# A change to a kernel

A Trainium2 kernel in raw Bass. Each change is traced through the code before it is run; then its result is given, and at the end why.

## The kernel

This version passes the check below. Parts that the changes do not touch are left out, as marked.

~~~python
import concourse.bass as bass
from concourse import mybir
from contextlib import ExitStack
class Stage:
    def __init__(self, sem, per):
        self.sem, self.per = sem, per
    def at(self, b, k):
        return b * self.per + (k + 1)
def mamba_moe_retention(nc: bass.Bass, x, w_bf, w_dt, vec_bf, w_f, vec_f, ffn_bias, w1, w2, out):
    fp32 = mybir.dt.float32
    bf16 = mybir.dt.bfloat16
    i32 = mybir.dt.int32
    ALU = mybir.AluOpType
    ACT = mybir.ActivationFunctionType
    AX = mybir.AxisListType
    P = 128
    B, L, M = x.shape
    T = L // P
    C = 512
    H = L // C
    TC = C // P
    ND = 2
    N = 16
    TAPS = 4
    PAD = TAPS - 1
    R = w_dt.shape[0]
    E, _, F = w1.shape
    NF = F // P
    CAP = B * L // E
    S = H * N
    EPS = 1e-5
    FAR = 65536.0
    x_v = x.rearrange("b (t p) m -> b p t m", p=P)
    out_v = out.rearrange("b (h t p) m -> b h p t m", p=P, h=H)
    slot_x = nc.dram_tensor("slot_x", (E * CAP, M), fp32, kind="Internal").ap()
    slot_y = nc.dram_tensor("slot_y", (E * CAP, M), fp32, kind="Internal").ap()
    x1_d = nc.dram_tensor("x1_d", (B, P, T * M), fp32, kind="Internal").ap()
    slot_d = nc.dram_tensor("slot_d", (B, P, T), i32, kind="Internal").ap()
    gate_d = nc.dram_tensor("gate_d", (B, P, T), fp32, kind="Internal").ap()
    ctx = ExitStack()
    with ctx:
        def sb(name, shape, dt=fp32):
            return ctx.enter_context(nc.sbuf_tensor(name, shape, dt))
        def sem(name):
            return ctx.enter_context(nc.semaphore(name))
        stages = {}
        def stage(engine, name, per):
            s = Stage(sem(name), per)
            stages.setdefault(engine, []).append(s)
            return s
# ... lines 51 to 65 left out
        wq, wv, wo, wg_, wffT, aux1, aux2 = [wf[:, i * M:(i + 1) * M] for i in range(7)]
        w_gate = wf[:, 7 * M:7 * M + E]
        vecf = sb("vecf", [P, 3])
        lam, ln_g, ln_b = [vecf[:, i:i + 1] for i in range(3)]
        ffb = sb("ffb", [P, M])
        ffp = sb("ffp", [P, M])
        ffm = sb("ffm", [P, M])
        lam_row = sb("lam_row", [P, C])
        ident = sb("ident", [P, P])
        identb = sb("identb", [P, P], bf16)
        onesf = sb("onesf", [P, P])
# ... lines 77 to 85 left out
        X = sb("X", [P, T, M])
        st = sb("st", [P, T, 6])
        mv = sb("mv", [P, T, 2])
        ve = sb("ve", [P, T])
        rstd = sb("rstd", [P, T])
# ... lines 91 to 98 left out
        dtu = sb("dtu", [P, ND, L])
        sp_a = sb("sp_a", [P, ND, C])
        sp_l = sb("sp_l", [P, ND, C])
# ... lines 102 to 109 left out
        x1 = sb("x1", [P, T, M])
        xn1 = sb("xn1", [P, T, M])
# ... lines 112 to 115 left out
        r_sm = sb("r_sm", [P, T])
        gate = sb("gate", [P, T])
# ... lines 118 to 125 left out
        slot_f = sb("slot_f", [P, T])
        slot = sb("slot", [P, T], i32)
# ... lines 128 to 133 left out
        g_x1 = X
        g_y = x1
        x2 = xn1
        xn2T = xn1T
        state = dbu[:, 0, :, :]
        ret = dbu[:, 1, :, :]
        sgate = hs[:, 0, :, :]
        retn = hs[:, 1, :, :]
        retT = hc[:, 0, :, :]
        y4 = hc[:, 1, :, :]
        x3 = sb("x3", [P, T, M])
        xn = sb("xn", [P, T, M])
        xn3T = sp_a
        ffs = sp_l
        fft = sp_r
        res = dtu[:, :, 0:C]
        slot2 = sb("slot2", [P, T], i32)
        gate2 = sb("gate2", [P, T])
        st2 = sb("st2", [P, T, 6])
        mv2 = sb("mv2", [P, T, 2])
        ve2 = sb("ve2", [P, T])
        rstd2 = sb("rstd2", [P, T])
        bank = [ctx.enter_context(nc.psum_tensor(f"bank{i}", [P, C], fp32)) for i in range(8)]
# ... lines 157 to 161 left out
        x1_out, route_out, scattered = sem("x1_out"), sem("route_out"), sem("scattered")
# ... lines 163 to 166 left out
        l2_in, gathered, out_done = sem("l2_in"), sem("gathered"), sem("out_done")
        dve_fence, pool_fence, sp_fence = sem("dve_fence"), sem("pool_fence"), sem("sp_fence")
        c_pool, c_dve, c_act, c_pe, g_zero = sem("c_pool"), sem("c_dve"), sem("c_act"), sem("c_pe"), sem("g_zero")
# ... lines 170 to 184 left out
        x1d, stat1, aggr1, nrm1 = [stage("dve", n, k) for n, k in
                                   (("x1d", H), ("stat1", T), ("aggr1", T), ("nrm1", T))]
        eps2, rs2 = stage("pool", "eps2", 1), stage("pool", "rs2", 1)
        te1, exd = stage("act", "te1", H), stage("act", "exd", 1)
        route = stage("dve", "route", 18)
        etr, eup, edn = [stage("pe", n, k) for n, k in (("etr", 2), ("eup", 2 * NF), ("edn", 2))]
        ete, erl, eod = stage("dve", "ete", 2), stage("act", "erl", 2 * NF), stage("dve", "eod", 2)
        x2d, stat2, aggr2, nrm2, yst, yag, ynr = [
            stage("dve", n, T) for n in ("x2d", "stat2", "aggr2", "nrm2", "yst", "yag", "ynr")]
        stat3, aggr3, nrm3 = [stage("dve", n, T) for n in ("stat3", "aggr3", "nrm3")]
        retd, stated, y4d, x3d, ffd, resd = [
            stage("dve", n, H) for n in ("retd", "stated", "y4d", "x3d", "ffd", "resd")]
        eps3, rs3, eps4, rs4, eps5, rs5 = [
            stage("pool", n, H) for n in ("eps3", "rs3", "eps4", "rs4", "eps5", "rs5")]
        tr2, qvg, trY, trN, oP, tr3, ffP = [
            stage("pe", n, H) for n in ("tr2", "qvg", "trY", "trN", "oP", "tr3", "ffP")]
        te2, sgd, aff, te3, fft_d = [stage("act", n, H) for n in ("te2", "sgd", "aff", "te3", "fft_d")]
        N_POOL, N_DVE = 13, 1 + 1 + ND * TAPS + 5
        block = ctx.enter_context(nc.Block())
        def credit(eng, engine):
            for s in stages[engine]:
                eng.sem_inc(s.sem, 1)
        def wait(eng, s, b, k):
            eng.wait_ge(s.sem, s.at(b, k))
        def fence(eng, own):
            eng.sem_inc(own, 1)
        @block.sync
        def _(sp):
            sp.dma_start(vbf[:, :], vec_bf).then_inc(vbf_in, 16)
            sp.dma_start(wbf[:, :], w_bf).then_inc(wbf_in, 16)
            sp.dma_start(wdt[:, :], w_dt).then_inc(wdt_in, 16)
            with sp.Fori(0, B) as b:
                wait(sp, x1d, b, 0)
                fence(sp, sp_fence)
                sp.dma_start(X[:, :, :], x_v[bass.ds(b, 1)].squeeze(0)).then_inc(x_in, 16)
                sp.wait_ge(x_in, b * 16 + 16)
                fence(sp, sp_fence)
                wait(sp, x1d, b, H)
                fence(sp, sp_fence)
                sp.dma_start(x1_d[bass.ds(b, 1)].squeeze(0), x1[:, :, :].rearrange("p t m -> p (t m)")).then_inc(x1_out, 16)
                wait(sp, route, b, 18)
                fence(sp, sp_fence)
                sp.dma_start(slot_d[bass.ds(b, 1)].squeeze(0), slot[:, :]).then_inc(route_out, 16)
                sp.dma_start(gate_d[bass.ds(b, 1)].squeeze(0), gate[:, :]).then_inc(route_out, 16)
                sp.wait_ge(x1_out, b * 16 + 16)
                fence(sp, sp_fence)
                sp.wait_ge(route_out, b * 32 + 32)
                fence(sp, sp_fence)
            sp.wait_ge(scattered, 16 * B * T)
            with sp.Fori(0, E // 2) as e:
                for k in range(2):
                    wait(sp, eup, e, NF * k)
                    fence(sp, sp_fence)
                    sp.dma_start(ew1[:, k, :], w1[bass.ds(2 * e + k, 1)].squeeze(0)).then_inc(w1_in[k], 16)
                    wait(sp, etr, e, k)
                    fence(sp, sp_fence)
                    sp.dma_start(ex[:, k, :].rearrange("p (t m) -> p t m", t=TC),
                                 slot_x[bass.ds((2 * e + k) * CAP, CAP), :].rearrange("(t p) m -> p t m", p=P)).then_inc(ex_in[k], 16)
                    wait(sp, edn, e, k)
                    fence(sp, sp_fence)
                    sp.dma_start(ew2[:, k, :].rearrange("p (f m) -> p f m", f=NF),
                                 w2[bass.ds(2 * e + k, 1)].squeeze(0).rearrange("(f p) m -> p f m", p=P)).then_inc(w2_in[k], 16)
                for k in range(2):
                    wait(sp, eod, e, k + 1)
                    fence(sp, sp_fence)
                    sp.dma_start(slot_y[bass.ds((2 * e + k) * CAP, CAP), :].rearrange("(t p) m -> p t m", p=P),
                                 eo[:, k, :].rearrange("p (t m) -> p t m", t=TC)).then_inc(eo_out[k], 16)
                for k in range(2):
                    sp.wait_ge(eo_out[k], e * 16 + 16)
                    fence(sp, sp_fence)
            with sp.Fori(0, B) as b:
                wait(sp, x2d, b, 0)
                fence(sp, sp_fence)
                sp.dma_start(g_x1[:, :, :].rearrange("p t m -> p (t m)"), x1_d[bass.ds(b, 1)].squeeze(0)).then_inc(l2_in, 16)
                sp.dma_start(slot2[:, :], slot_d[bass.ds(b, 1)].squeeze(0)).then_inc(l2_in, 16)
                sp.dma_start(gate2[:, :], gate_d[bass.ds(b, 1)].squeeze(0)).then_inc(l2_in, 16)
                sp.wait_ge(l2_in, b * 48 + 48)
                fence(sp, sp_fence)
                for h in range(H):
                    wait(sp, resd, b, h + 1)
                    fence(sp, sp_fence)
                    sp.dma_start(out_v[bass.ds(b, 1), h].squeeze(0), res[:, h, :].rearrange("p (t m) -> p t m", t=TC)).then_inc(out_done, 16)
                    sp.wait_ge(out_done, b * (16 * H) + 16 * (h + 1))
                    fence(sp, sp_fence)
            sp.wait_ge(out_done, 16 * B * H)
        @block.gpsimd
        def _(pool):
            credit(pool, "pool")
            pool.memset(identb[:, :], 0.0).then_inc(c_pool, 1)
            pool.memset(ident[:, :], 0.0).then_inc(c_pool, 1)
            pool.memset(sel[:, :, :], 0.0).then_inc(c_pool, 1)
            pool.memset(tri[:, :], 0.0).then_inc(c_pool, 1)
            pool.memset(half_neg[:, :], -0.5).then_inc(c_pool, 1)
# ... lines 278 to 293 left out
            def inv_sqrt(vin, vtmp, vout, s_var, k_var, s_eps, s_out, b, k, cols):
                wait(pool, s_var, b, k_var)
                fence(pool, pool_fence)
                pool.tensor_scalar(vtmp, vin, EPS, None, ALU.add).then_inc(s_eps.sem, 1)
                wait(pool, s_eps, b, k + 1)
                pool.tensor_tensor(vout, vtmp, half_neg[:, 0:cols], ALU.pow).then_inc(s_out.sem, 1)
            with pool.Fori(0, B) as b:
# ... lines 301 to 315 left out
                for t in range(T):
                    pool.indirect_dma_start(slot_x, bass.IndirectOffsetOnAxis(slot[:, t:t + 1], 0), xn1[:, t, :], None,
                                            bounds_check=E * CAP - 1, oob_is_err=False).then_inc(scattered, 16)
                pool.wait_ge(scattered, b * (16 * T) + 16 * T)
            for k in range(2):
                pool.wait_ge(eo_out[k], 16 * (E // 2))
            with pool.Fori(0, B) as b:
                wait(pool, x2d, b, 0)
                fence(pool, pool_fence)
                pool.memset(g_y[:, :, :], 0.0).then_inc(g_zero, 1)
                pool.wait_ge(g_zero, b + 1)
                pool.wait_ge(l2_in, b * 48 + 48)
                fence(pool, pool_fence)
                for t in range(T):
                    pool.indirect_dma_start(g_y[:, t, :], None, slot_y, bass.IndirectOffsetOnAxis(slot2[:, t:t + 1], 0),
                                            bounds_check=E * CAP - 1, oob_is_err=False).then_inc(gathered, 16)
                for h in range(H):
                    ts = slice(h * TC, (h + 1) * TC)
                    inv_sqrt(mv2[:, ts, 1], ve2[:, ts], rstd2[:, ts], aggr2, TC * (h + 1), eps3, rs3, b, h, TC)
                    inv_sqrt(mv2[:, ts, 1], ve2[:, ts], rstd2[:, ts], yag, TC * (h + 1), eps4, rs4, b, h, TC)
                    inv_sqrt(mv2[:, ts, 1], ve2[:, ts], rstd2[:, ts], aggr3, TC * (h + 1), eps5, rs5, b, h, TC)
        @block.scalar
        def _(act):
            credit(act, "act")
            act.dma_start(wf[:, :], w_f).then_inc(wf_in, 16)
            act.dma_start(vecf[:, :], vec_f).then_inc(vecf_in, 16)
            act.dma_start(ffb[:, :], ffn_bias).then_inc(ffb_in, 16)
            act.wait_ge(c_dve, 1)
            act.dma_start(slot_x.rearrange("(t p) m -> p t m", p=P),
# ... lines 345 to 398 left out
            with act.Fori(0, B) as b:
                for h in range(H):
                    cs = slice(h * C, (h + 1) * C)
                    wait(act, tr2, b, h + 1)
                    act.activation(xn2T[:, cs], bank[0][:, :], ACT.Copy).then_inc(te2.sem, 1)
                    wait(act, qvg, b, h + 1)
                    act.activation(sgate[:, h, :], bank[3][:, :], ACT.Silu).then_inc(sgd.sem, 1)
                    wait(act, trN, b, h + 1)
                    act.activation(retT[:, h, :], bank[5][:, :], ACT.Identity, bias=ln_b, scale=ln_g).then_inc(aff.sem, 1)
                    wait(act, tr3, b, h + 1)
                    act.activation(xn3T[:, h, :], bank[0][:, :], ACT.Copy).then_inc(te3.sem, 1)
                    wait(act, ffd, b, h + 1)
                    act.activation(fft[:, h, :], ffs[:, h, :], ACT.Tanh).then_inc(fft_d.sem, 1)
        @block.vector
        def _(dve):
            credit(dve, "dve")
            dve.memset(zrow[:, :], 0.0).then_inc(c_dve, 1)
            dve.wait_ge(vbf_in, 16)
            dve.tensor_copy(vf[:, :], vbf[:, :]).then_inc(c_dve, 1)
            dve.wait_ge(c_dve, 2)
            dve.wait_ge(c_pool, N_POOL)
# ... lines 420 to 428 left out
            def layer_norm(src, stv, mvv, rsv, dst, ks, s_st, s_ag, s_rs, rs_k, s_nr, b, k0):
                n = len(ks)
                for t in ks:
                    dve.bn_stats(stv[:, t, :], src(t)).then_inc(s_st.sem, 1)
                wait(dve, s_st, b, k0 + n)
                fence(dve, dve_fence)
                for t in ks:
                    dve.bn_aggr(mvv[:, t, :], stv[:, t, :]).then_inc(s_ag.sem, 1)
                wait(dve, s_ag, b, k0 + n)
                wait(dve, s_rs, b, rs_k)
                for t in ks:
                    dve.tensor_scalar(dst(t), src(t), mvv[:, t, 0:1], rsv[:, t:t + 1], ALU.subtract, ALU.mult).then_inc(s_nr.sem, 1)
            with dve.Fori(0, B) as b:
# ... lines 442 to 467 left out
                for s in range(S):
# ... lines 469 to 486 left out
                    if n == N - 1:
                        for d in range(ND):
# ... lines 489 to 494 left out
                            dve.tensor_tensor(yg[:, d, h * C:(h + 1) * C], y1[:, d, :], sz[:, d, h * C:(h + 1) * C],
                                              ALU.mult).then_inc(ygd.sem, 1)
                for h in range(H):
                    wait(dve, outp, b, h + 1)
                    dve.tensor_tensor(x1[:, h * TC:(h + 1) * TC, :], X[:, h * TC:(h + 1) * TC, :],
                                      bank[6 + h][:, :].rearrange("p (t m) -> p t m", t=TC), ALU.add).then_inc(x1d.sem, 1)
                wait(dve, x1d, b, H)
                layer_norm(lambda t: x1[:, t, :], st, mv, rstd, lambda t: xn1[:, t, :], range(T),
                           stat1, aggr1, rs2, 1, nrm1, b, 0)
                q = [0]
                def step(ins):
                    ins.then_inc(route.sem, 1)
                    q[0] += 1
                    wait(dve, route, b, q[0])
                def over_e(v):
                    return v.unsqueeze(2).to_broadcast([P, T, E])
# ... lines 511 to 521 left out
                step(dve.reciprocal(gate[:, :], r_sm[:, :]))
# ... lines 523 to 534 left out
                step(dve.tensor_tensor(loc[:, :, :], loc[:, :, :], mask[:, :, :], ALU.mult))
                dve.reduce_sum(slot_f[:, :], te(loc[:, :, :]), AX.X).then_inc(c_dve, 1)
                dve.wait_ge(c_dve, b + (N_DVE + 1))
                step(dve.tensor_copy(slot[:, :], slot_f[:, :]))
            with dve.Fori(0, E // 2) as e:
# ... lines 540 to 547 left out
            dve.tensor_scalar(lam_row[:, :], onesf[:, 0:1].to_broadcast([P, C]), lam, None, ALU.mult).then_inc(c_dve, 1)
            dve.wait_ge(c_pe, 1)
            dve.tensor_copy(ffp[:, :], bank[0][:, 0:M]).then_inc(c_dve, 1)
            dve.wait_ge(c_pe, 2)
            dve.tensor_copy(ffm[:, :], bank[1][:, 0:M]).then_inc(c_dve, 1)
            dve.wait_ge(c_dve, N_DVE + B + 3)
            with dve.Fori(0, B) as b:
                dve.wait_ge(gathered, b * (16 * T) + 16 * T)
                dve.wait_ge(l2_in, b * 48 + 48)
                for t in range(T):
                    dve.scalar_tensor_tensor(x2[:, t, :], g_y[:, t, :], gate2[:, t:t + 1], g_x1[:, t, :],
                                             ALU.mult, ALU.add).then_inc(x2d.sem, 1)
                wait(dve, x2d, b, T)
                for h in range(H):
                    ks = range(h * TC, (h + 1) * TC)
                    t4 = lambda v: v.rearrange("p (t m) -> p t m", t=TC)
                    layer_norm(lambda t: x2[:, t, :], st2, mv2, rstd2, lambda t: xn[:, t, :], ks,
                               stat2, aggr2, rs3, h + 1, nrm2, b, h * TC)
                    wait(dve, qvg, b, h + 1)
                    dve.tensor_tensor_scan(state[:, h, :], lam_row[:, :], bank[1][:, :],
                                           0.0 if h == 0 else state[:, h - 1, C - 1:C], ALU.mult, ALU.add).then_inc(stated.sem, 1)
                    wait(dve, stated, b, h + 1)
                    dve.tensor_tensor(ret[:, h, :], state[:, h, :], bank[2][:, :], ALU.mult).then_inc(retd.sem, 1)
                    wait(dve, trY, b, h + 1)
                    layer_norm(lambda t: bank[4][:, (t % TC) * M:(t % TC + 1) * M], st2, mv2, rstd2,
                               lambda t: retn[:, h, (t % TC) * M:(t % TC + 1) * M], ks,
                               yst, yag, rs4, h + 1, ynr, b, h * TC)
                    wait(dve, aff, b, h + 1)
                    wait(dve, sgd, b, h + 1)
                    dve.tensor_tensor(y4[:, h, :], retT[:, h, :], sgate[:, h, :], ALU.mult).then_inc(y4d.sem, 1)
                    wait(dve, oP, b, h + 1)
                    dve.tensor_tensor(x3[:, h * TC:(h + 1) * TC, :], x2[:, h * TC:(h + 1) * TC, :], t4(bank[6][:, :]), ALU.add).then_inc(x3d.sem, 1)
                    wait(dve, x3d, b, h + 1)
                    layer_norm(lambda t: x3[:, t, :], st2, mv2, rstd2, lambda t: xn[:, t, :], ks,
                               stat3, aggr3, rs5, h + 1, nrm3, b, h * TC)
                    wait(dve, ffP, b, h + 1)
                    dve.tensor_tensor(t4(ffs[:, h, :]), t4(bank[7][:, :]), ffb[:, :].unsqueeze(1).to_broadcast([P, TC, M]), ALU.add).then_inc(ffd.sem, 1)
                    wait(dve, fft_d, b, h + 1)
                    dve.tensor_tensor(t4(res[:, h, :]), x3[:, h * TC:(h + 1) * TC, :], t4(fft[:, h, :]), ALU.add).then_inc(resd.sem, 1)
        @block.tensor
        def _(pe):
            credit(pe, "pe")
            pe.wait_ge(c_pool, N_POOL)
            pe.wait_ge(wbf_in, 16)
            pe.wait_ge(wdt_in, 16)
# ... lines 593 to 631 left out
                def row(bk, j, h):
                    return pe.matmul(bank[bk][:, :], sel[:, j, :], bct[:, h * C:(h + 1) * C], start=True, stop=True)
# ... lines 634 to 695 left out
            wait(pe, eod, E // 2 - 1, 2)
            pe.matmul(bank[0][:, 0:M], aux1, wffT, start=True, stop=True).then_inc(c_pe, 1)
            pe.wait_ge(c_dve, N_DVE + B + 2)
            pe.matmul(bank[1][:, 0:M], ffp[:, :], aux2, start=True, stop=True).then_inc(c_pe, 1)
            pe.wait_ge(c_dve, N_DVE + B + 3)
            with pe.Fori(0, B) as b:
                for h in range(H):
                    cs = slice(h * C, (h + 1) * C)
                    wait(pe, nrm2, b, TC * (h + 1))
                    wait(pe, te3, b, h)
                    for t in range(TC):
                        last = pe.transpose(bank[0][:, t * P:(t + 1) * P], xn[:, h * TC + t, :], ident[:, :])
                    last.then_inc(tr2.sem, 1)
                    wait(pe, te2, b, h + 1)
                    wait(pe, retd, b, h)
                    pe.matmul(bank[1][:, :], wv, xn2T[:, cs], start=True, stop=True)
                    pe.matmul(bank[2][:, :], wq, xn2T[:, cs], start=True, stop=True)
                    wait(pe, sgd, b, h)
                    pe.matmul(bank[3][:, :], wg_, xn2T[:, cs], start=True, stop=True).then_inc(qvg.sem, 1)
                    wait(pe, retd, b, h + 1)
                    for t in range(TC):
                        last = pe.transpose(bank[4][:, t * P:(t + 1) * P], ret[:, h, t * P:(t + 1) * P], ident[:, :])
                    last.then_inc(trY.sem, 1)
                    wait(pe, ynr, b, TC * (h + 1))
                    for t in range(TC):
                        last = pe.transpose(bank[5][:, t * P:(t + 1) * P], retn[:, h, t * M:(t + 1) * M], ident[:, :])
                    last.then_inc(trN.sem, 1)
                    wait(pe, y4d, b, h + 1)
                    for t in range(TC):
                        last = pe.matmul(bank[6][:, t * M:(t + 1) * M], y4[:, h, t * P:(t + 1) * P], wo, start=True, stop=True)
                    last.then_inc(oP.sem, 1)
                    wait(pe, nrm3, b, TC * (h + 1))
                    for t in range(TC):
                        last = pe.transpose(bank[0][:, t * P:(t + 1) * P], xn[:, h * TC + t, :], ident[:, :])
                    last.then_inc(tr3.sem, 1)
                    wait(pe, te3, b, h + 1)
                    for t in range(TC):
                        last = pe.matmul(bank[7][:, t * M:(t + 1) * M], xn3T[:, h, t * P:(t + 1) * P], ffm[:, :], start=True, stop=True)
                    last.then_inc(ffP.sem, 1)
def kernel(**inputs):
# ... lines 736 to 740 left out
    P = 128
    def by_part(v):
        d = v.shape[0] // P
        return v.reshape(d, P, -1).transpose(1, 0, 2).reshape(P, -1)
    arrays = {
# ... lines 746 to 753 left out
        "ffn_bias": np.tile(a["L1_ffn_bias"][None, :], (P, 1)),
# ... lines 755 to 759 left out
    args = [nc.dram_tensor(k, v.shape, mb.dt.from_np(v.dtype), kind="ExternalInput").ap() for k, v in arrays.items()]
    out = nc.dram_tensor("out", a["L0_attn_x"].shape, mb.dt.float32, kind="ExternalOutput").ap()
# ... lines 762 to 764 left out
~~~

## The check

Each version is built for the chip and then run in the instruction-level simulator with its race detector on. The run must end, and the outputs must be finite and agree with the reference within bounds. A version can fail by a data race, a semaphore race, a deadlock, NaN or inf, wrong values, a read of memory that it has not written, or a refusal by the build. The simulator fills memory that was never written with NaN and refuses most reads of bytes that still belong to an earlier tile.

## Change 1, to the kernel above

~~~diff
--- before.py
+++ after.py
@@ -34,9 +34,6 @@
     out_v = out.rearrange("b (h t p) m -> b h p t m", p=P, h=H)
     slot_x = nc.dram_tensor("slot_x", (E * CAP, M), fp32, kind="Internal").ap()
     slot_y = nc.dram_tensor("slot_y", (E * CAP, M), fp32, kind="Internal").ap()
-    x1_d = nc.dram_tensor("x1_d", (B, P, T * M), fp32, kind="Internal").ap()
-    slot_d = nc.dram_tensor("slot_d", (B, P, T), i32, kind="Internal").ap()
-    gate_d = nc.dram_tensor("gate_d", (B, P, T), fp32, kind="Internal").ap()
     ctx = ExitStack()
     with ctx:
         def sb(name, shape, dt=fp32):
@@ -67,7 +64,7 @@
         w_gate = wf[:, 7 * M:7 * M + E]
         vecf = sb("vecf", [P, 3])
         lam, ln_g, ln_b = [vecf[:, i:i + 1] for i in range(3)]
-        ffb = sb("ffb", [P, M])
+        ffb = sb("ffb", [1, C])
         ffp = sb("ffp", [P, M])
         ffm = sb("ffm", [P, M])
         lam_row = sb("lam_row", [P, C])
@@ -107,14 +104,15 @@
         carry = sb("carry", [P, N, ND])
         y1 = sb("y1", [P, ND, C], bf16)
         yg = sb("yg", [P, ND, L], bf16)
-        x1 = sb("x1", [P, T, M])
+        xa = sb("xa", [P, B * T, M])
+        slot_all = sb("slot_all", [P, B * T], i32)
+        gate_all = sb("gate_all", [P, B * T])
         xn1 = sb("xn1", [P, T, M])
         xn1T = sb("xn1T", [P, L])
         r_mx = sb("r_mx", [P, T])
         r_sh = sb("r_sh", [P, T, E])
         r_ex = sb("r_ex", [P, T, E])
         r_sm = sb("r_sm", [P, T])
-        gate = sb("gate", [P, T])
         r_pr = sb("r_pr", [P, T, E])
         r_pm = sb("r_pm", [P, T])
         mask = sb("mask", [P, E, T], bf16)
@@ -131,9 +129,7 @@
         exT = sb("exT", [P, 2, C])
         eh = sb("eh", [P, NF, C])
         eo = sb("eo", [P, 2, TC * M])
-        g_x1 = X
-        g_y = x1
-        x2 = xn1
+        g_y = X
         xn2T = xn1T
         state = dbu[:, 0, :, :]
         ret = dbu[:, 1, :, :]
@@ -141,32 +137,31 @@
         retn = hs[:, 1, :, :]
         retT = hc[:, 0, :, :]
         y4 = hc[:, 1, :, :]
-        x3 = sb("x3", [P, T, M])
-        xn = sb("xn", [P, T, M])
+        x3 = dtu[:, :, :].rearrange("p d (t m) -> p (d t) m", m=M)
+        xn2 = xn1
+        xn3 = sb("xn3", [P, T, M])
         xn3T = sp_a
-        ffs = sp_l
         fft = sp_r
-        res = dtu[:, :, 0:C]
+        res = sp_l
         slot2 = sb("slot2", [P, T], i32)
-        gate2 = sb("gate2", [P, T])
-        st2 = sb("st2", [P, T, 6])
-        mv2 = sb("mv2", [P, T, 2])
-        ve2 = sb("ve2", [P, T])
-        rstd2 = sb("rstd2", [P, T])
+        ln_a, ln_y, ln_f = [[sb(f"{v}_{n}", shape) for v, shape in
+                             (("st", [P, T, 6]), ("mv", [P, T, 2]), ("ve", [P, T]), ("rs", [P, T]))]
+                            for n in ("a", "y", "f")]
         bank = [ctx.enter_context(nc.psum_tensor(f"bank{i}", [P, C], fp32)) for i in range(8)]
         bank2b = bank[2][:, :].bitcast(bf16)
         wbf_in, wdt_in, vbf_in, wf_in, vecf_in, ffb_in = [
             sem(n) for n in ("wbf_in", "wdt_in", "vbf_in", "wf_in", "vecf_in", "ffb_in")]
         x_in = sem("x_in")
         slots_zeroed = sem("slots_zeroed")
-        x1_out, route_out, scattered = sem("x1_out"), sem("route_out"), sem("scattered")
+        scattered = sem("scattered")
         w1_in = [sem("w1_in0"), sem("w1_in1")]
         w2_in = [sem("w2_in0"), sem("w2_in1")]
         ex_in = [sem("ex_in0"), sem("ex_in1")]
         eo_out = [sem("eo_out0"), sem("eo_out1")]
-        l2_in, gathered, out_done = sem("l2_in"), sem("gathered"), sem("out_done")
+        gathered = [sem("gathered0"), sem("gathered1")]
+        out_done = [sem("out_done0"), sem("out_done1")]
         dve_fence, pool_fence, sp_fence = sem("dve_fence"), sem("pool_fence"), sem("sp_fence")
-        c_pool, c_dve, c_act, c_pe, g_zero = sem("c_pool"), sem("c_dve"), sem("c_act"), sem("c_pe"), sem("g_zero")
+        c_pool, c_dve, c_act, c_pe, g_zero = sem("c_pool"), sem("c_dve"), sem("c_act"), sem("c_pe"), sem("c_pool2")
         stat, aggr, nrm = stage("dve", "stat", T), stage("dve", "aggr", T), stage("dve", "nrm", T)
         eps1, rs1 = stage("pool", "eps1", 1), stage("pool", "rs1", 1)
         xtr, inp, conv, xpr, dtp = [stage("pe", n, k) for n, k in
@@ -186,19 +181,19 @@
                                    (("x1d", H), ("stat1", T), ("aggr1", T), ("nrm1", T))]
         eps2, rs2 = stage("pool", "eps2", 1), stage("pool", "rs2", 1)
         te1, exd = stage("act", "te1", H), stage("act", "exd", 1)
-        route = stage("dve", "route", 18)
+        route, slotd = stage("dve", "route", 18), stage("dve", "slotd", 1)
         etr, eup, edn = [stage("pe", n, k) for n, k in (("etr", 2), ("eup", 2 * NF), ("edn", 2))]
         ete, erl, eod = stage("dve", "ete", 2), stage("act", "erl", 2 * NF), stage("dve", "eod", 2)
-        x2d, stat2, aggr2, nrm2, yst, yag, ynr = [
-            stage("dve", n, T) for n in ("x2d", "stat2", "aggr2", "nrm2", "yst", "yag", "ynr")]
-        stat3, aggr3, nrm3 = [stage("dve", n, T) for n in ("stat3", "aggr3", "nrm3")]
-        retd, stated, y4d, x3d, ffd, resd = [
-            stage("dve", n, H) for n in ("retd", "stated", "y4d", "x3d", "ffd", "resd")]
-        eps3, rs3, eps4, rs4, eps5, rs5 = [
-            stage("pool", n, H) for n in ("eps3", "rs3", "eps4", "rs4", "eps5", "rs5")]
-        tr2, qvg, trY, trN, oP, tr3, ffP = [
-            stage("pe", n, H) for n in ("tr2", "qvg", "trY", "trN", "oP", "tr3", "ffP")]
-        te2, sgd, aff, te3, fft_d = [stage("act", n, H) for n in ("te2", "sgd", "aff", "te3", "fft_d")]
+        x2d, stat2, aggr2, nrm2, yst, yag, ynr, stat3, aggr3, nrm3 = [
+            stage("dve", n, T) for n in ("x2d", "stat2", "aggr2", "nrm2", "yst", "yag", "ynr", "stat3", "aggr3", "nrm3")]
+        retd, stated, y4d, x3d = [stage("dve", n, H) for n in ("retd", "stated", "y4d", "x3d")]
+        eps3, rs3, eps4, rs4, eps5, rs5, resd = [
+            stage("pool", n, H) for n in ("eps3", "rs3", "eps4", "rs4", "eps5", "rs5", "resd")]
+        gprep = stage("pool", "gprep", 2)
+        tr2, vq, gp, trY, trN, oP, tr3, ffP = [
+            stage("pe", n, H) for n in ("tr2", "vq", "gp", "trY", "trN", "oP", "tr3", "ffP")]
+        te2, sgd, aff, te3, fftd = [stage("act", n, H) for n in ("te2", "sgd", "aff", "te3", "fftd")]
+        sent = stage("sp", "sent", 1)
         N_POOL, N_DVE = 13, 1 + 1 + ND * TAPS + 5
         block = ctx.enter_context(nc.Block())
         def credit(eng, engine):
@@ -210,6 +205,7 @@
             eng.sem_inc(own, 1)
         @block.sync
         def _(sp):
+            credit(sp, "sp")
             sp.dma_start(vbf[:, :], vec_bf).then_inc(vbf_in, 16)
             sp.dma_start(wbf[:, :], w_bf).then_inc(wbf_in, 16)
             sp.dma_start(wdt[:, :], w_dt).then_inc(wdt_in, 16)
@@ -218,17 +214,6 @@
                 fence(sp, sp_fence)
                 sp.dma_start(X[:, :, :], x_v[bass.ds(b, 1)].squeeze(0)).then_inc(x_in, 16)
                 sp.wait_ge(x_in, b * 16 + 16)
-                fence(sp, sp_fence)
-                wait(sp, x1d, b, H)
-                fence(sp, sp_fence)
-                sp.dma_start(x1_d[bass.ds(b, 1)].squeeze(0), x1[:, :, :].rearrange("p t m -> p (t m)")).then_inc(x1_out, 16)
-                wait(sp, route, b, 18)
-                fence(sp, sp_fence)
-                sp.dma_start(slot_d[bass.ds(b, 1)].squeeze(0), slot[:, :]).then_inc(route_out, 16)
-                sp.dma_start(gate_d[bass.ds(b, 1)].squeeze(0), gate[:, :]).then_inc(route_out, 16)
-                sp.wait_ge(x1_out, b * 16 + 16)
-                fence(sp, sp_fence)
-                sp.wait_ge(route_out, b * 32 + 32)
                 fence(sp, sp_fence)
             sp.wait_ge(scattered, 16 * B * T)
             with sp.Fori(0, E // 2) as e:
@@ -253,20 +238,13 @@
                     sp.wait_ge(eo_out[k], e * 16 + 16)
                     fence(sp, sp_fence)
             with sp.Fori(0, B) as b:
-                wait(sp, x2d, b, 0)
-                fence(sp, sp_fence)
-                sp.dma_start(g_x1[:, :, :].rearrange("p t m -> p (t m)"), x1_d[bass.ds(b, 1)].squeeze(0)).then_inc(l2_in, 16)
-                sp.dma_start(slot2[:, :], slot_d[bass.ds(b, 1)].squeeze(0)).then_inc(l2_in, 16)
-                sp.dma_start(gate2[:, :], gate_d[bass.ds(b, 1)].squeeze(0)).then_inc(l2_in, 16)
-                sp.wait_ge(l2_in, b * 48 + 48)
-                fence(sp, sp_fence)
                 for h in range(H):
                     wait(sp, resd, b, h + 1)
                     fence(sp, sp_fence)
-                    sp.dma_start(out_v[bass.ds(b, 1), h].squeeze(0), res[:, h, :].rearrange("p (t m) -> p t m", t=TC)).then_inc(out_done, 16)
-                    sp.wait_ge(out_done, b * (16 * H) + 16 * (h + 1))
-                    fence(sp, sp_fence)
-            sp.wait_ge(out_done, 16 * B * H)
+                    sp.dma_start(out_v[bass.ds(b, 1), h].squeeze(0), res[:, h, :].rearrange("p (t m) -> p t m", t=TC)).then_inc(out_done[h], 16)
+                for h in range(H):
+                    sp.wait_ge(out_done[h], b * 16 + 16)
+                fence(sp, sent.sem)
         @block.gpsimd
         def _(pool):
             credit(pool, "pool")
@@ -319,21 +297,42 @@
                 pool.wait_ge(scattered, b * (16 * T) + 16 * T)
             for k in range(2):
                 pool.wait_ge(eo_out[k], 16 * (E // 2))
-            with pool.Fori(0, B) as b:
+            def gather(b):
                 wait(pool, x2d, b, 0)
                 fence(pool, pool_fence)
-                pool.memset(g_y[:, :, :], 0.0).then_inc(g_zero, 1)
-                pool.wait_ge(g_zero, b + 1)
-                pool.wait_ge(l2_in, b * 48 + 48)
+                pool.memset(g_y[:, :, :], 0.0).then_inc(gprep.sem, 1)
+                pool.tensor_copy(slot2[:, :], slot_all[:, bass.ds(b * T, T)]).then_inc(gprep.sem, 1)
+                wait(pool, gprep, b, 2)
                 fence(pool, pool_fence)
                 for t in range(T):
                     pool.indirect_dma_start(g_y[:, t, :], None, slot_y, bass.IndirectOffsetOnAxis(slot2[:, t:t + 1], 0),
-                                            bounds_check=E * CAP - 1, oob_is_err=False).then_inc(gathered, 16)
+                                            bounds_check=E * CAP - 1, oob_is_err=False).then_inc(gathered[t // TC], 16)
+            def norms(ln, s_var, s_eps, s_out, b):
                 for h in range(H):
                     ts = slice(h * TC, (h + 1) * TC)
-                    inv_sqrt(mv2[:, ts, 1], ve2[:, ts], rstd2[:, ts], aggr2, TC * (h + 1), eps3, rs3, b, h, TC)
-                    inv_sqrt(mv2[:, ts, 1], ve2[:, ts], rstd2[:, ts], yag, TC * (h + 1), eps4, rs4, b, h, TC)
-                    inv_sqrt(mv2[:, ts, 1], ve2[:, ts], rstd2[:, ts], aggr3, TC * (h + 1), eps5, rs5, b, h, TC)
+                    inv_sqrt(ln[1][:, ts, 1], ln[2][:, ts], ln[3][:, ts], s_var, TC * (h + 1), s_eps, s_out, b, h, TC)
+            def results(b):
+                wait(pool, sent, b, 0)
+                for h in range(H):
+                    wait(pool, fftd, b, h + 1)
+                    fence(pool, pool_fence)
+                    pool.tensor_tensor(res[:, h, :], x3[:, h * TC:(h + 1) * TC, :].rearrange("p t m -> p (t m)"), fft[:, h, :], ALU.add).then_inc(resd.sem, 1)
+            gather(0)
+            norms(ln_a, aggr2, eps3, rs3, 0)
+            gather(1)
+            with pool.Fori(1, B - 1) as b:
+                norms(ln_y, yag, eps4, rs4, b - 1)
+                norms(ln_a, aggr2, eps3, rs3, b)
+                gather(b + 1)
+                norms(ln_f, aggr3, eps5, rs5, b - 1)
+                results(b - 1)
+            norms(ln_y, yag, eps4, rs4, B - 2)
+            norms(ln_a, aggr2, eps3, rs3, B - 1)
+            norms(ln_f, aggr3, eps5, rs5, B - 2)
+            results(B - 2)
+            norms(ln_y, yag, eps4, rs4, B - 1)
+            norms(ln_f, aggr3, eps5, rs5, B - 1)
+            results(B - 1)
         @block.scalar
         def _(act):
             credit(act, "act")
@@ -396,19 +395,31 @@
                         wait(act, edn, e, k)
                         act.activation(eh[:, f, :], bank[2 + f][:, :], ACT.Relu).then_inc(erl.sem, 1)
             act.preload_act_table_set("silu_and_others")
-            with act.Fori(0, B) as b:
-                for h in range(H):
-                    cs = slice(h * C, (h + 1) * C)
+            def mixer_in(b):
+                for h in range(H):
                     wait(act, tr2, b, h + 1)
-                    act.activation(xn2T[:, cs], bank[0][:, :], ACT.Copy).then_inc(te2.sem, 1)
-                    wait(act, qvg, b, h + 1)
+                    act.activation(xn2T[:, h * C:(h + 1) * C], bank[0][:, :], ACT.Copy).then_inc(te2.sem, 1)
+                for h in range(H):
+                    wait(act, gp, b, h + 1)
                     act.activation(sgate[:, h, :], bank[3][:, :], ACT.Silu).then_inc(sgd.sem, 1)
+            def mixer_affine(b):
+                for h in range(H):
                     wait(act, trN, b, h + 1)
-                    act.activation(retT[:, h, :], bank[5][:, :], ACT.Identity, bias=ln_b, scale=ln_g).then_inc(aff.sem, 1)
+                    act.activation(retT[:, h, :], bank[6][:, :], ACT.Identity, bias=ln_b, scale=ln_g).then_inc(aff.sem, 1)
+            def feed_forward(b):
+                for h in range(H):
                     wait(act, tr3, b, h + 1)
                     act.activation(xn3T[:, h, :], bank[0][:, :], ACT.Copy).then_inc(te3.sem, 1)
-                    wait(act, ffd, b, h + 1)
-                    act.activation(fft[:, h, :], ffs[:, h, :], ACT.Tanh).then_inc(fft_d.sem, 1)
+                    wait(act, ffP, b, h + 1)
+                    wait(act, resd, b, 0)
+                    act.activation(fft[:, h, :], bank[6][:, :], ACT.Tanh).then_inc(fftd.sem, 1)
+            mixer_in(0)
+            with act.Fori(1, B) as b:
+                mixer_affine(b - 1)
+                mixer_in(b)
+                feed_forward(b - 1)
+            mixer_affine(B - 1)
+            feed_forward(B - 1)
         @block.vector
         def _(dve):
             credit(dve, "dve")
@@ -496,10 +507,11 @@
                                               ALU.mult).then_inc(ygd.sem, 1)
                 for h in range(H):
                     wait(dve, outp, b, h + 1)
-                    dve.tensor_tensor(x1[:, h * TC:(h + 1) * TC, :], X[:, h * TC:(h + 1) * TC, :],
+                    dve.tensor_tensor(xa[:, bass.ds(b * T + h * TC, TC), :], X[:, h * TC:(h + 1) * TC, :],
                                       bank[6 + h][:, :].rearrange("p (t m) -> p t m", t=TC), ALU.add).then_inc(x1d.sem, 1)
                 wait(dve, x1d, b, H)
-                layer_norm(lambda t: x1[:, t, :], st, mv, rstd, lambda t: xn1[:, t, :], range(T),
+                fence(dve, dve_fence)
+                layer_norm(lambda t: xa[:, bass.ds(b * T + t, 1), :].rearrange("p t m -> p (t m)"), st, mv, rstd, lambda t: xn1[:, t, :], range(T),
                            stat1, aggr1, rs2, 1, nrm1, b, 0)
                 q = [0]
                 def step(ins):
@@ -519,7 +531,8 @@
                 step(dve.tensor_tensor(te(mask[:, :, :]), r_pr[:, :, :], over_e(r_pm[:, :]), ALU.is_equal))
                 wait(dve, exd, b, 1)
                 step(dve.reduce_sum(r_sm[:, :], r_ex[:, :, :], AX.X))
-                step(dve.reciprocal(gate[:, :], r_sm[:, :]))
+                fence(dve, dve_fence)
+                step(dve.reciprocal(gate_all[:, bass.ds(b * T, T)], r_sm[:, :]))
                 cum = bank[5][:, 0:E * T].rearrange("p (e t) -> p e t", t=T)
                 tot = bank[5][:, E * T:2 * E * T]
                 wait(dve, cnt, b, 1)
@@ -535,6 +548,7 @@
                 step(dve.tensor_tensor(loc[:, :, :], loc[:, :, :], mask[:, :, :], ALU.mult))
                 dve.reduce_sum(slot_f[:, :], te(loc[:, :, :]), AX.X).then_inc(c_dve, 1)
                 dve.wait_ge(c_dve, b + (N_DVE + 1))
+                dve.tensor_scalar(slot_all[:, bass.ds(b * T, T)], slot_f[:, :], 1.0, None, ALU.mult).then_inc(slotd.sem, 1)
                 step(dve.tensor_copy(slot[:, :], slot_f[:, :]))
             with dve.Fori(0, E // 2) as e:
                 for k in range(2):
@@ -551,39 +565,86 @@
             dve.wait_ge(c_pe, 2)
             dve.tensor_copy(ffm[:, :], bank[1][:, 0:M]).then_inc(c_dve, 1)
             dve.wait_ge(c_dve, N_DVE + B + 3)
-            with dve.Fori(0, B) as b:
-                dve.wait_ge(gathered, b * (16 * T) + 16 * T)
-                dve.wait_ge(l2_in, b * 48 + 48)
-                for t in range(T):
-                    dve.scalar_tensor_tensor(x2[:, t, :], g_y[:, t, :], gate2[:, t:t + 1], g_x1[:, t, :],
+            def t4(v):
+                return v.rearrange("p (t m) -> p t m", t=TC)
+            def ln_stats(src, ln, h, s_st, s_ag, b):
+                for t in range(h * TC, (h + 1) * TC):
+                    dve.bn_stats(ln[0][:, t, :], src(t)).then_inc(s_st.sem, 1)
+                wait(dve, s_st, b, TC * (h + 1))
+                fence(dve, dve_fence)
+                for t in range(h * TC, (h + 1) * TC):
+                    dve.bn_aggr(ln[1][:, t, :], ln[0][:, t, :]).then_inc(s_ag.sem, 1)
+            def ln_apply(src, dst, ln, h, s_ag, s_rs, s_nr, b):
+                wait(dve, s_ag, b, TC * (h + 1))
+                wait(dve, s_rs, b, h + 1)
+                for t in range(h * TC, (h + 1) * TC):
+                    dve.tensor_scalar(dst(t), src(t), ln[1][:, t, 0:1], ln[3][:, t:t + 1], ALU.subtract, ALU.mult).then_inc(s_nr.sem, 1)
+            def x2_of(b):
+                return lambda t: xa[:, bass.ds(b * T + t, 1), :].rearrange("p t m -> p (t m)")
+            ret_of = lambda t: bank[4 + t // TC][:, (t % TC) * M:(t % TC + 1) * M]
+            retn_of = lambda t: retn[:, t // TC, (t % TC) * M:(t % TC + 1) * M]
+            def take_rows(b, h):
+                dve.wait_ge(gathered[h], b * (16 * TC) + 16 * TC)
+                for t in range(h * TC, (h + 1) * TC):
+                    dve.scalar_tensor_tensor(x2_of(b)(t), g_y[:, t, :], gate_all[:, bass.ds(b * T + t, 1)], x2_of(b)(t),
                                              ALU.mult, ALU.add).then_inc(x2d.sem, 1)
-                wait(dve, x2d, b, T)
-                for h in range(H):
-                    ks = range(h * TC, (h + 1) * TC)
-                    t4 = lambda v: v.rearrange("p (t m) -> p t m", t=TC)
-                    layer_norm(lambda t: x2[:, t, :], st2, mv2, rstd2, lambda t: xn[:, t, :], ks,
-                               stat2, aggr2, rs3, h + 1, nrm2, b, h * TC)
-                    wait(dve, qvg, b, h + 1)
-                    dve.tensor_tensor_scan(state[:, h, :], lam_row[:, :], bank[1][:, :],
-                                           0.0 if h == 0 else state[:, h - 1, C - 1:C], ALU.mult, ALU.add).then_inc(stated.sem, 1)
-                    wait(dve, stated, b, h + 1)
-                    dve.tensor_tensor(ret[:, h, :], state[:, h, :], bank[2][:, :], ALU.mult).then_inc(retd.sem, 1)
-                    wait(dve, trY, b, h + 1)
-                    layer_norm(lambda t: bank[4][:, (t % TC) * M:(t % TC + 1) * M], st2, mv2, rstd2,
-                               lambda t: retn[:, h, (t % TC) * M:(t % TC + 1) * M], ks,
-                               yst, yag, rs4, h + 1, ynr, b, h * TC)
-                    wait(dve, aff, b, h + 1)
-                    wait(dve, sgd, b, h + 1)
-                    dve.tensor_tensor(y4[:, h, :], retT[:, h, :], sgate[:, h, :], ALU.mult).then_inc(y4d.sem, 1)
-                    wait(dve, oP, b, h + 1)
-                    dve.tensor_tensor(x3[:, h * TC:(h + 1) * TC, :], x2[:, h * TC:(h + 1) * TC, :], t4(bank[6][:, :]), ALU.add).then_inc(x3d.sem, 1)
-                    wait(dve, x3d, b, h + 1)
-                    layer_norm(lambda t: x3[:, t, :], st2, mv2, rstd2, lambda t: xn[:, t, :], ks,
-                               stat3, aggr3, rs5, h + 1, nrm3, b, h * TC)
-                    wait(dve, ffP, b, h + 1)
-                    dve.tensor_tensor(t4(ffs[:, h, :]), t4(bank[7][:, :]), ffb[:, :].unsqueeze(1).to_broadcast([P, TC, M]), ALU.add).then_inc(ffd.sem, 1)
-                    wait(dve, fft_d, b, h + 1)
-                    dve.tensor_tensor(t4(res[:, h, :]), x3[:, h * TC:(h + 1) * TC, :], t4(fft[:, h, :]), ALU.add).then_inc(resd.sem, 1)
+                wait(dve, x2d, b, TC * (h + 1))
+                fence(dve, dve_fence)
+                ln_stats(x2_of(b), ln_a, h, stat2, aggr2, b)
+            def norm_rows(b, h):
+                ln_apply(x2_of(b), lambda t: xn2[:, t, :], ln_a, h, aggr2, rs3, nrm2, b)
+            def retain(b, h):
+                wait(dve, vq, b, h + 1)
+                dve.tensor_tensor_scan(state[:, h, :], lam_row[:, :], bank[1][:, :],
+                                       0.0 if h == 0 else state[:, h - 1, C - 1:C], ALU.mult, ALU.add).then_inc(stated.sem, 1)
+                wait(dve, stated, b, h + 1)
+                wait(dve, trY, b, 0)
+                dve.tensor_tensor(ret[:, h, :], state[:, h, :], bank[2][:, :], ALU.mult).then_inc(retd.sem, 1)
+            def ret_stats(b, h):
+                wait(dve, trY, b, h + 1)
+                fence(dve, dve_fence)
+                ln_stats(ret_of, ln_y, h, yst, yag, b)
+            def ret_norm(b, h):
+                ln_apply(ret_of, retn_of, ln_y, h, yag, rs4, ynr, b)
+            def gate_ret(b, h):
+                wait(dve, aff, b, h + 1)
+                wait(dve, sgd, b, h + 1)
+                dve.tensor_tensor(y4[:, h, :], retT[:, h, :], sgate[:, h, :], ALU.mult).then_inc(y4d.sem, 1)
+            def residual(b, h):
+                wait(dve, oP, b, h + 1)
+                wait(dve, resd, b, 0)
+                dve.tensor_tensor(x3[:, h * TC:(h + 1) * TC, :], xa[:, bass.ds(b * T + h * TC, TC), :], t4(bank[7][:, :]), ALU.add).then_inc(x3d.sem, 1)
+                wait(dve, x3d, b, h + 1)
+                fence(dve, dve_fence)
+                ln_stats(lambda t: x3[:, t, :], ln_f, h, stat3, aggr3, b)
+            def norm_ff(b, h):
+                ln_apply(lambda t: x3[:, t, :], lambda t: xn3[:, t, :], ln_f, h, aggr3, rs5, nrm3, b)
+            for h in range(H):
+                take_rows(0, h)
+            for h in range(H):
+                norm_rows(0, h)
+            for h in range(H):
+                retain(0, h)
+            with dve.Fori(1, B) as b:
+                ret_stats(b - 1, 0)
+                ret_stats(b - 1, 1)
+                take_rows(b, 0)
+                ret_norm(b - 1, 0)
+                ret_norm(b - 1, 1)
+                take_rows(b, 1)
+                norm_rows(b, 0)
+                norm_rows(b, 1)
+                gate_ret(b - 1, 0)
+                gate_ret(b - 1, 1)
+                retain(b, 0)
+                residual(b - 1, 0)
+                retain(b, 1)
+                residual(b - 1, 1)
+                norm_ff(b - 1, 0)
+                norm_ff(b - 1, 1)
+            for f in (ret_stats, ret_norm, gate_ret, residual, norm_ff):
+                for h in range(H):
+                    f(B - 1, h)
         @block.tensor
         def _(pe):
             credit(pe, "pe")
@@ -698,40 +759,81 @@
             pe.wait_ge(c_dve, N_DVE + B + 2)
             pe.matmul(bank[1][:, 0:M], ffp[:, :], aux2, start=True, stop=True).then_inc(c_pe, 1)
             pe.wait_ge(c_dve, N_DVE + B + 3)
-            with pe.Fori(0, B) as b:
-                for h in range(H):
-                    cs = slice(h * C, (h + 1) * C)
-                    wait(pe, nrm2, b, TC * (h + 1))
-                    wait(pe, te3, b, h)
-                    for t in range(TC):
-                        last = pe.transpose(bank[0][:, t * P:(t + 1) * P], xn[:, h * TC + t, :], ident[:, :])
-                    last.then_inc(tr2.sem, 1)
-                    wait(pe, te2, b, h + 1)
-                    wait(pe, retd, b, h)
-                    pe.matmul(bank[1][:, :], wv, xn2T[:, cs], start=True, stop=True)
-                    pe.matmul(bank[2][:, :], wq, xn2T[:, cs], start=True, stop=True)
-                    wait(pe, sgd, b, h)
-                    pe.matmul(bank[3][:, :], wg_, xn2T[:, cs], start=True, stop=True).then_inc(qvg.sem, 1)
-                    wait(pe, retd, b, h + 1)
-                    for t in range(TC):
-                        last = pe.transpose(bank[4][:, t * P:(t + 1) * P], ret[:, h, t * P:(t + 1) * P], ident[:, :])
-                    last.then_inc(trY.sem, 1)
-                    wait(pe, ynr, b, TC * (h + 1))
-                    for t in range(TC):
-                        last = pe.transpose(bank[5][:, t * P:(t + 1) * P], retn[:, h, t * M:(t + 1) * M], ident[:, :])
-                    last.then_inc(trN.sem, 1)
-                    wait(pe, y4d, b, h + 1)
-                    for t in range(TC):
-                        last = pe.matmul(bank[6][:, t * M:(t + 1) * M], y4[:, h, t * P:(t + 1) * P], wo, start=True, stop=True)
-                    last.then_inc(oP.sem, 1)
-                    wait(pe, nrm3, b, TC * (h + 1))
-                    for t in range(TC):
-                        last = pe.transpose(bank[0][:, t * P:(t + 1) * P], xn[:, h * TC + t, :], ident[:, :])
-                    last.then_inc(tr3.sem, 1)
-                    wait(pe, te3, b, h + 1)
-                    for t in range(TC):
-                        last = pe.matmul(bank[7][:, t * M:(t + 1) * M], xn3T[:, h, t * P:(t + 1) * P], ffm[:, :], start=True, stop=True)
-                    last.then_inc(ffP.sem, 1)
+            def rows_T(b, h, first=False):
+                wait(pe, nrm2, b, TC * (h + 1))
+                if not first:
+                    wait(pe, te3, b - 1, 0)
+                wait(pe, te2, b, h)
+                for t in range(TC):
+                    last = pe.transpose(bank[0][:, t * P:(t + 1) * P], xn2[:, h * TC + t, :], ident[:, :])
+                last.then_inc(tr2.sem, 1)
+            def project(b, h):
+                cs = slice(h * C, (h + 1) * C)
+                wait(pe, te2, b, h + 1)
+                wait(pe, retd, b, h)
+                pe.matmul(bank[1][:, :], wv, xn2T[:, cs], start=True, stop=True)
+                pe.matmul(bank[2][:, :], wq, xn2T[:, cs], start=True, stop=True).then_inc(vq.sem, 1)
+                wait(pe, sgd, b, h)
+                pe.matmul(bank[3][:, :], wg_, xn2T[:, cs], start=True, stop=True).then_inc(gp.sem, 1)
+            def ret_T(b, h):
+                wait(pe, retd, b, h + 1)
+                wait(pe, ynr, b, 0)
+                for t in range(TC):
+                    last = pe.transpose(bank[4 + h][:, t * P:(t + 1) * P], ret[:, h, t * P:(t + 1) * P], ident[:, :])
+                last.then_inc(trY.sem, 1)
+            def retn_T(b, h):
+                wait(pe, ynr, b, TC * (h + 1))
+                if h == 0:
+                    wait(pe, fftd, b, 0)
+                else:
+                    wait(pe, aff, b, h)
+                for t in range(TC):
+                    last = pe.transpose(bank[6][:, t * P:(t + 1) * P], retn[:, h, t * M:(t + 1) * M], ident[:, :])
+                last.then_inc(trN.sem, 1)
+            def project_out(b, h):
+                wait(pe, y4d, b, h + 1)
+                wait(pe, x3d, b, h)
+                for t in range(TC):
+                    last = pe.matmul(bank[7][:, t * M:(t + 1) * M], y4[:, h, t * P:(t + 1) * P], wo, start=True, stop=True)
+                last.then_inc(oP.sem, 1)
+            def feed(b, h, after):
+                wait(pe, nrm3, b, TC * (h + 1))
+                after()
+                for t in range(TC):
+                    last = pe.transpose(bank[0][:, t * P:(t + 1) * P], xn3[:, h * TC + t, :], ident[:, :])
+                last.then_inc(tr3.sem, 1)
+                if h == 0:
+                    wait(pe, aff, b, H)
+                else:
+                    wait(pe, fftd, b, h)
+                pe.matmul(bank[6][:, :], onesf[0:1, :], ffb[:, :], start=True, stop=False)
+                wait(pe, te3, b, h + 1)
+                for t in range(TC):
+                    last = pe.matmul(bank[6][:, t * M:(t + 1) * M], xn3T[:, h, t * P:(t + 1) * P], ffm[:, :], start=False, stop=(t == TC - 1))
+                last.then_inc(ffP.sem, 1)
+            rows_T(0, 0, True)
+            rows_T(0, 1, True)
+            for h in range(H):
+                project(0, h)
+                ret_T(0, h)
+            with pe.Fori(1, B) as b:
+                retn_T(b - 1, 0)
+                retn_T(b - 1, 1)
+                rows_T(b, 0)
+                project(b, 0)
+                project_out(b - 1, 0)
+                rows_T(b, 1)
+                project(b, 1)
+                ret_T(b, 0)
+                project_out(b - 1, 1)
+                feed(b - 1, 0, lambda: wait(pe, te2, b, H))
+                ret_T(b, 1)
+                feed(b - 1, 1, lambda: wait(pe, te3, b - 1, 1))
+            for f in (retn_T, project_out):
+                for h in range(H):
+                    f(B - 1, h)
+            for h in range(H):
+                feed(B - 1, h, lambda: wait(pe, te3, B - 1, h))
 def kernel(**inputs):
     import numpy as np
     import concourse.bacc as bacc
@@ -751,7 +853,7 @@
         "w_f": np.concatenate([a["L1_attn_Wq"].T, a["L1_attn_Wv"].T, a["L1_attn_Wo"].T, a["L1_attn_Wg"].T,
                                a["L1_ffn_weight"].T, a["L1_ffn_aux_weight1"], a["L1_ffn_aux_weight2"], a["L0_ffn_wg"]], 1),
         "vec_f": np.stack([np.repeat(a["L1_attn_decay"][:, 1, 0], P // a["L1_attn_decay"].shape[0]), a["L1_attn_ln_g"], a["L1_attn_ln_b"]], 1),
-        "ffn_bias": np.tile(a["L1_ffn_bias"][None, :], (P, 1)),
+        "ffn_bias": np.tile(a["L1_ffn_bias"], 4)[None, :],
         "w1": a["L0_ffn_w1"],
         "w2": a["L0_ffn_w2"],
     }
~~~

### Trace

1. The diff, hunk by hunk.
   - DRAM staging `x1_d`, `slot_d`, `gate_d` goes.
   - `ffb` becomes `[1, C]`. `xa`, `slot_all`, `gate_all` hold all batches.
   - `g_y = X`, `x3` views `dtu`, `res = sp_l`, `xn2 = xn1`, and three norm sets replace one.
   - `gathered` and `out_done` split in two; `slotd`, `gprep`, `sent`, `vq`, `gp` are new, and `resd` moves to Pool.
   - SP loses its staging DMAs.
   - Pool, ACT, DVE and PE run the last phase as a pipeline over `b`.
   - Bias becomes a K=1 matmul into bank 6.

2. Shapes. M=128 follows from the transposes, and `H` and `ND` are both 2 in the views, so L=1024, T=8, TC=4. `x3` views `dtu` `[P,2,1024]` as `[P,16,128]`; only rows 0..7 are used, inside `dtu[:,0,:]`. `ffb` receives `np.tile(bias, 4)[None]`, 512 values, matching `(t m)`. `onesf[0:1, :]` by `ffb` gives `[128,512]`, one full bank. `xa` costs 4 KiB per batch per partition; B and the other sizes are left out, so no total can be formed.

3. Are the aliases free at first use? Pool memsets X in `gather(0)`, after `pool.wait_ge(eo_out[k], ...)`. Those DMAs follow `eod` on DVE, after all phase-1 `x1d` reads. `xn1` was read by scatters that SP awaited at `16 * B * T`. `sp_l` is written by Pool only after `fftd`, which comes through ACT, PE and DVE. DVE itself reuses `dtu`, behind its waits on `dbud`.

4. Do `slot_all` and `gate_all` reach their readers? `slotd` has no waiter. Its write precedes the `route` copy and all `eod` work on DVE; Pool's read follows `eo_out`. The skill's PSUM page gives DVE a strict FIFO queue, and its Vector page says the next op starts only after the pipe empties, so the write is older than `eod`. The next `slot_f` write is behind the waited `route` step of the `slot` copy. `gate_all` is written and read on DVE with waited `route` steps between.

5. Gather counts. Each half issues four DMAs, hence 64; `gathered[h]` is awaited at 64(b+1). Could batch b+1 fill batch b's count? `gather(b+1)` waits `x2d` at 8(b+1)+1, reached only after DVE consumed both halves of b. `gprep` at 2(b+1)+1 covers credit, memset and copy. The same `x2d` wait protects `slot2`. Closed.

6. Prologue, b=0. Pool: gather(0), `aggr2` norms, gather(1). DVE: both `take_rows`, `norm_rows`, then `retain(0,0)`. PE transposes both halves, `project(0,0)`, then `ret_T(0,0)` on `retd`=2; `project(0,1)` needs the same. ACT copies both halves before Silu, and PE has issued both transposes. No cycle.

7. Body b=1, a possible hang. ACT copies `tr2(1,·)` twice before any Silu, while PE runs `project(1,0)` and `project_out(0,0)` between `rows_T(1,0)` and `rows_T(1,1)`. Does that need a Silu of batch 1? `project(1,0)` wants `sgd(1,0)`=3, all of batch 0; `project_out(0,0)` wants `y4d`=2, from batch 0's `aff` and `sgd`. DVE reaches `gate_ret` after norms whose Pool work needs only `aggr2`/`yag`. `project(1,1)` wants `retd`=4 from `retain(1,0)`, which has `vq`=4. `project_out(0,1)` wants `x3d`=2; DVE does `residual(0,0)` before `retain(1,1)`. `feed(0,0)` then gets `nrm3` after `residual(0,1)`. All advance.

8. Last trips. Pool's loop stops at b=B-2, having gathered B-1; its tail supplies ln_y(B-2), ln_a(B-1), ln_f(B-2), results(B-2), exactly what DVE's b=B-1 body takes. The epilogues agree: both `ret_norm`, `gate_ret`, then `residual(0)` frees bank 7 for `project_out(1)`. The lambda in the last `feed` is called immediately, so h is current.

9. Banks. Bank 0: `rows_T(b,0)` awaits `te3` through b-2; `feed(b-1,0)` awaits `te2(b,H)`; `feed(b-1,1)` awaits the first `te3`. Banks 1 and 2 are held by `retd`, bank 3 by `sgd`, banks 4 and 5 by `ynr(b,0)`, bank 7 by `x3d`. Bank 6 alternates: `retn_T` waits `fftd(b,0)` then `aff`, `feed` waits `aff(b,H)` then `fftd`. No other group enters bank 6 between the bias `start=True` and the `start=False` matmuls, so they add onto bits the bias set across all 512 columns, as the skill's PSUM page describes.

10. Is `sgate` overwritten too early? `project(b,0)` does not wait for `gate_ret(b-1,0)`. ACT, however, awaits `tr2(b,2)` before Silu h=0, and PE issues that only after `project_out(b-1,0)` waited `y4d`. For h=1, `project(b,1)` waits `retd(b,1)`, incremented on DVE behind `gate_ret(b-1,1)`. Queue order closes it, with less margin than a direct wait.

11. Other reuse. `x3`, `xn3`: `residual` waits `resd(b,0)`, behind `ffP`, so PE has read. `fft` waits `resd`; `res` waits `sent`, raised after both `out_done` halves. `ret` waits `trY(b,0)`; `retn` follows `aff`; `retT` and `y4` are behind `oP`. `xn2` is behind `vq`, and `xn3T` behind `ffP`. `rs` in each norm set is rewritten only after a statistic issued past a PE or Pool round trip that includes the old reader.

12. Operands and counts. Pool reads only SBUF in `results`, with fp32 operands. DVE's fp32-to-int32 multiply by 1.0 keeps small slot numbers exact. `tensor_scalar` and `bn_stats` read PSUM through one tensor operand. `ffb_in`'s wait is in left-out lines; the old DVE reader already needed it, and PE follows DVE. `c_dve` totals are unchanged, since `slotd` is separate. A register-offset pointer scalar, `gate_all[:, bass.ds(...)]`, is a new form; the Trainium skill does not say whether it is limited.

13. Weighing. No failure was reached. The riskiest new access is ACT's Silu into `sgate[:, 1, :]`, closed by `wait(pe, retd, b, h)` behind DVE's in-order `gate_ret`. Remaining doubt is about the unseen space total, dynamic operand forms, and how the detector treats same-engine order. The forecast is a pass.

Verdict before the run: it passes the check (chance of passing: 77 in 100).

### Result

The version passed the check.

## Why change 1 passed

A near version failed with a data race:

~~~text
RaceCondition: Single-core race (core 0)
WRITE(sp_l) without proper synchronization with prior op READ(sp_l) that updates out_done0 to 16, but this WRITE only waited on out_done0 >= 0. The prior op is SDMA packets on HWDGE queue of SP (qSPDynamicHW) engines 0,1,2,3,4,5,6,7,8,9,10,11,12,13,14,15 (#39 on engine 0).
Prior Instruction I-168 :  SP DMACopy out=[dt.float32@out_set:R[SP_tmp_166][[128, 128], [16384, 4], [1, 128]], R64[SP_bcreg1_lo:SP_bcreg1_hi]] in=[dt.float32@sp_l_set:[[1024, 128], [128, 4], [1, 128]], R64[SP_bcreg1_lo:SP_bcreg1_hi]] queue=qSPDynamicHW mode=Copy oob_is_err=True cce_op=AluOpType.bypass single_packet=False ant_dge_precooked=True  update:S[out_done0]+=16
[cut]
~~~

From that version to this one:

~~~diff
--- before.py
+++ after.py
@@ -194,4 +194,5 @@
             stage("pe", n, H) for n in ("tr2", "vq", "gp", "trY", "trN", "oP", "tr3", "ffP")]
         te2, sgd, aff, te3, fftd = [stage("act", n, H) for n in ("te2", "sgd", "aff", "te3", "fftd")]
+        sent = stage("sp", "sent", 1)
         N_POOL, N_DVE = 13, 1 + 1 + ND * TAPS + 5
         block = ctx.enter_context(nc.Block())
@@ -205,4 +206,5 @@
         @block.sync
         def _(sp):
+            credit(sp, "sp")
             sp.dma_start(vbf[:, :], vec_bf).then_inc(vbf_in, 16)
             sp.dma_start(wbf[:, :], w_bf).then_inc(wbf_in, 16)
@@ -241,6 +243,7 @@
                     fence(sp, sp_fence)
                     sp.dma_start(out_v[bass.ds(b, 1), h].squeeze(0), res[:, h, :].rearrange("p (t m) -> p t m", t=TC)).then_inc(out_done[h], 16)
-            for h in range(H):
-                sp.wait_ge(out_done[h], 16 * B)
+                for h in range(H):
+                    sp.wait_ge(out_done[h], b * 16 + 16)
+                fence(sp, sent.sem)
         @block.gpsimd
         def _(pool):
@@ -310,4 +313,5 @@
                     inv_sqrt(ln[1][:, ts, 1], ln[2][:, ts], ln[3][:, ts], s_var, TC * (h + 1), s_eps, s_out, b, h, TC)
             def results(b):
+                wait(pool, sent, b, 0)
                 for h in range(H):
                     wait(pool, fftd, b, h + 1)
@@ -408,4 +412,5 @@
                     act.activation(xn3T[:, h, :], bank[0][:, :], ACT.Copy).then_inc(te3.sem, 1)
                     wait(act, ffP, b, h + 1)
+                    wait(act, resd, b, 0)
                     act.activation(fft[:, h, :], bank[6][:, :], ACT.Tanh).then_inc(fftd.sem, 1)
             mixer_in(0)
~~~

The place most easily broken is `res`, the view of `sp_l`. In `results`, Pool writes `res[:, h, :]` for batch b. SP's output DMA reads the same bytes and finishes asynchronously. `wait(pool, fftd, b, h + 1)` orders only the producer of `fft`, not that DMA.

The line that keeps it right is `wait(pool, sent, b, 0)`. `sent` has `per` 1, so the threshold is b + 1. `credit(sp, "sp")` supplies 1, which admits batch 0. Batch 1 needs 2, and SP raises `sent` only through `fence(sp, sent.sem)`, after `sp.wait_ge(out_done[h], b * 16 + 16)` for both halves. That is the full count the DMA page requires before landed data may be assumed.

The near version had no `sent`. It waited for `out_done` only once, after the loop. Its message says a WRITE of `sp_l` "only waited on out_done0 >= 0" while I-168, reading `sp_l`, raises `out_done0` to 16. The writing instruction is cut from the message; in the last phase, the only write of `sp_l` in the code is the `tensor_tensor` in `results`.

The rule comes from the message and the DMA page: a buffer read by an SP DMA may be rewritten by a compute instruction only after a wait that shows its completion. The `wait(act, resd, b, 0)` line added alongside guards `fft`, which this message does not name.

The trace in hindsight. Step 11 decided it: "`res` waits `sent`, raised after both `out_done` halves" is exactly what the near version lacked. It gets one clause, and step 13 names the `sgate` write as riskiest instead.

Step 4 is false in "the next op starts only after the pipe empties". The Vector page adds that a next op not held starts earlier, and that the DRAIN is not a data-visibility fence. The conclusion leans on queue order only up to the waited increments of `route` and `eod`: `slotd` has no printed waiter. The simulator accepted this; on a chip, not run.

Step 8 is wrong in one item: DVE's b=B-1 body does not take `results(B-2)`. Its `residual(B-2, h)` waits for `resd` only through batch B-3, and the epilogue's `residual(B-1, h)` is what waits for `results(B-2)`.

Step 12's `ffb_in` remark rests on left-out lines. The pass settles, for the build and simulator, the doubts about space, the `gate_all` scalar offset and same-engine order.

To carry over. When a change moves the writer of a DMA-read staging buffer to another engine and drops the per-transfer completion wait, check that the next write waits on something raised only after that DMA's full count.
